# A change to a kernel

A Trainium2 kernel in Tile. Each change is traced through the code before it is run; then its result is given, and at the end why.

## The inputs

From the reference program:

~~~python
kernel_name = 'mk_gnn_resnorm_d1_gnn_r8_658456'
_drawn_inputs = setup_inputs
def setup_inputs(seed: int=0):
    np.random.seed(seed)
    _w = jnp.asarray
    def _rec_inputs():
        import jax
        import jax.numpy as jnp
        _gk = jax.random.key(seed)
        x = -0.0005121 + 1.001 * jax.random.normal(jax.random.fold_in(_gk, 1), (12500, 64), jnp.float32)
        src = jax.random.randint(jax.random.fold_in(_gk, 2), (400000,), 0, 12500, jnp.int32)
        dst = jnp.minimum((12500 * jax.random.uniform(jax.random.fold_in(_gk, 3), (400000,)) ** 2.0).astype(jnp.int32), 99999)
        _o = jnp.argsort(dst, stable=True)
        src = src[_o]
        dst = dst[_o]
        edge_attr_64 = -9.77346e-05 + 0.999888 * jax.random.normal(jax.random.fold_in(_gk, 12), (400000, 64), jnp.float32)
        return (x, src, dst, edge_attr_64)
    x, src, dst, edge_attr_64 = _rec_inputs()
    def _L0_gnn_setup():
        import jax, jax.numpy as jnp
        import numpy as np
        N_NODES = 6250
        N_EDGES = 100000
        NDIM_IN = 64
        EDIM = 64
        NDIM_OUT = 64
        key = jax.random.key(seed)
        ks = jax.random.split(key, 8)
        def xav(k, shape):
            fan_in, fan_out = (shape[0], shape[-1])
            std = np.sqrt(2.0) * np.sqrt(2.0 / (fan_in + fan_out))
            return jax.random.normal(k, shape, dtype=jnp.float32) * std
        return {'nfeats': jax.random.normal(ks[0], (N_NODES, NDIM_IN), dtype=jnp.float32), 'efeats': jax.random.normal(ks[1], (N_EDGES, EDIM), dtype=jnp.float32), 'W_ne': xav(ks[2], (NDIM_IN + EDIM, NDIM_OUT)), 'W_attn': xav(ks[3], (2 * NDIM_IN + EDIM, 1)), 'b_attn': jnp.zeros((1,), dtype=jnp.float32), 'W_out': xav(ks[4], (NDIM_IN + NDIM_OUT, NDIM_OUT)), 'src': jax.random.randint(ks[5], (N_EDGES,), 0, N_NODES, dtype=jnp.int64 if jax.config.jax_enable_x64 else jnp.int32), 'dst': jax.random.randint(ks[6], (N_EDGES,), 0, N_NODES, dtype=jnp.int64 if jax.config.jax_enable_x64 else jnp.int32)}
    _L0_gnn_all = _L0_gnn_setup()
    _L0_gnn_in = {k: v for k, v in _L0_gnn_all.items() if k in ('W_ne', 'W_attn', 'b_attn', 'W_out')}
    del _L0_gnn_all
    return {'x': x, 'src': src, 'dst': dst, 'edge_attr_64': edge_attr_64, 'L0_gnn_W_ne': _L0_gnn_in['W_ne'], 'L0_gnn_W_attn': _L0_gnn_in['W_attn'], 'L0_gnn_b_attn': _L0_gnn_in['b_attn'], 'L0_gnn_W_out': _L0_gnn_in['W_out']}
def setup_inputs(seed=0):
    import zlib
    import numpy as np
    out = dict(_drawn_inputs(seed))
    spreads = {}
    factors = {}
    for name, (base, spread) in spreads.items():
        noise = np.random.default_rng([zlib.crc32(name.encode()), seed]).standard_normal(out[name].shape)
        drawn = base * np.exp(spread * noise) if base else spread * noise
        out[name] = jnp.asarray(drawn.astype(out[name].dtype))
    for name, factor in factors.items():
        out[name] = (out[name] * factor).astype(out[name].dtype)
    return out
~~~

## The kernel

This version passes the check below. Parts that the changes do not touch are left out, as marked.

~~~python
from contextlib import ExitStack, nullcontext
import concourse.bass as bass
import concourse.tile as tile
from concourse import mybir
from concourse.bass import ds
from concourse.masks import make_identity
from concourse._compat import with_exitstack
F32 = mybir.dt.float32
I32 = mybir.dt.int32
AF = mybir.ActivationFunctionType
OP = mybir.AluOpType
AX = mybir.AxisListType
P = 128
# ... lines 14 to 21 left out
S = 48
BG = 32
BIG = 5
LOWS = 6
SG = 4
# ... lines 27 to 35 left out
EACH = max(n for _, n in LOOKS + EACHS)
CHUNKS = ((34, 1), (15, 1), (10, 1), (9, 3), (8, 1), (4, 1), (7, 1), (3, 1), (6, 1), (4, 1), (6, 1), (3, 1), (4, 2), (3, 1))
NODS = ((14, 2), (34, 3), (63, 4), (89, 5), (108, 6), (138, 7), (146, 8))
FIT = 5
# ... lines 40 to 42 left out
NOD = NODS[-1][1]
DBL = 4
HB = 4
RING = 2048
NBC = 4
LATE = 8.0
NOW = 2
HALF = 2
# ... lines 51 to 53 left out
def sorted_path(ctx, tc, x, dst, idx, edge, w_ne, w_attn, b_attn, w_out, out, flag):
    nc = tc.nc
    N, D = x.shape
    E = edge.shape[0]
    NB = (N + P - 1) // P
    NFULL = N // P
    TAIL = N - NFULL * P
# ... lines 61 to 65 left out
    const = ctx.enter_context(tc.tile_pool(name="const", bufs=1))
# ... lines 67 to 73 left out
    DG = sum(ROUNDS)
# ... lines 75 to 90 left out
    chunk_ends = {sum(chunk_sizes[:c + 1]): n for c, n in enumerate(chunk_sizes)}
# ... lines 92 to 113 left out
    for i in range(2):
        nc.vector.memset(d3s[i], N)
# ... lines 116 to 118 left out
    ends_of, pens_of, line = strip[0:1], strip[32:33], strip[64:65]
    ini = const.tile([P, 8], F32, name="ini")
    acc = const.tile([P, RING + S], F32, name="acc")
    xall = const.tile([P, NB, EW], F32, name="xall")
    table = dram.tile([NB * P, EW], F32, name="table")
    SD = (NB * P + 2 * S - 1) // S * S
    sdflat = dram.tile([SD], F32, name="sdflat")
    wins = [dram.tile([P, S], F32, name=f"wins{k}") for k in range((NG + P - 1) // P)]
# ... lines 127 to 168 left out
    tiny = loop.enter_context(tc.tile_pool(name="tiny", bufs=2))
    psum = loop.enter_context(tc.tile_pool(name="psum", bufs=2, space=bass.MemoryType.PSUM))
    def cut(bank, *widths):
        at, out_ = 0, []
        for w in widths:
            out_.append(bank[:, at:at + w])
# ... lines 175 to 178 left out
    slots, count_, alpha, win, ysum = cut(fixed, S, P, T * BG, SG * S, SG * T)
    alpha0 = alpha
    alpha = alpha.rearrange("p (t g) -> p t g", t=T)
    win = win.rearrange("p (g s) -> p g s", g=SG)
    ysum = ysum.rearrange("p (g t) -> p g t", g=SG)
# ... lines 184 to 201 left out
        at = 0
# ... lines 203 to 231 left out
    def listed(k):
        g0, G = starts[k], sizes[k]
# ... lines 234 to 238 left out
        for a in range(0, G - last, SG if k == 0 else G):
            b = min(a + (SG if k == 0 else G), G - last)
# ... lines 241 to 246 left out
        g0, G = starts[k], sizes[k]
# ... lines 248 to 257 left out
    def rows_of_part(g0):
        if g0 not in rows_at:
            rows_at[g0] = feats.tile([P, SG, T, EW + D], F32, name="zx")
        return rows_at[g0]
    def edges(g0, n):
        zx = rows_of_part(g0)
        for g in range(min(n, NG - 1 - g0)):
            nc.sync.dma_start(out=zx[:, g, :, EW:EW + D],
                              in_=edge[(g0 + g) * GE:(g0 + g + 1) * GE, :].rearrange("(p t) f -> p t f", t=T))
        if g0 + n == NG:
            nc.sync.dma_start(out=zx[0:RP, n - 1, :, EW:EW + D],
                              in_=edge[E - REST:E, :].rearrange("(p t) f -> p t f", t=T))
        return zx[:, :, :, EW:EW + D]
    column = {}
    def columns_of(k):
        column[starts[k]] = chunks.tile([1, BS], I32, name="column", bufs=4)
        nc.sync.dma_start(out=column[starts[k]][:, 0:sizes[k]], in_=columns[starts[k]:starts[k] + sizes[k]].unsqueeze(0))
    def gather(g0, n, srcs, b0, plain):
        zx = rows_of_part(g0)
        for g in range(n):
            for t in range(T):
                r = RP if g0 + g == NG - 1 else P
                at = srcs[0:r, g0 + g - b0, t:t + 1]
                nc.gpsimd.indirect_dma_start(
                    out=zx[0:r, g, t, 1:EW] if plain else zx[0:r, g, t, 0:EW], out_offset=None,
                    in_=x[:, :] if plain else table[:, :],
                    in_offset=bass.IndirectOffsetOnAxis(ap=at, axis=0))
        return zx
    fetched, early, won = {}, {}, set()
    def ahead_of(g0, n, b0):
        Sk = widths[starts.index(b0)]
        if g0 not in early and b0 == starts[-1]:
            early[g0], early[g0 + n] = edges(g0, n), edges(*follows[g0][0:2])
        ze = early.pop(g0) if g0 in early else edges(g0, n)
        wrow = tiny.tile([P, SG, S], F32, name="wrow")[:, :, 0:Sk]
        for k in range(g0 // P, (g0 + n - 1) // P + 1):
            a, b1 = max(g0, k * P), min(g0 + n, (k + 1) * P)
            by = nc.sync if b0 > DG else nc.scalar
            by.dma_start(out=wrow[:, a - g0:b1 - g0, :],
                              in_=wins[k][a - k * P:b1 - k * P, 0:Sk].unsqueeze(0).to_broadcast([P, b1 - a, Sk]))
        fetched[g0] = ze, wrow
    def rows_of(g0, n):
        assert g0 + n < NG or n == 1
        return RP if g0 + n == NG else P
    def win_ahead(g0, n, b0):
        r = rows_of(g0, n)
        Sk = widths[starts.index(b0)]
        nc.scalar.activation(win[0:r, 0:n, 0:Sk], fetched[g0][1][0:r, 0:n, :], AF.Copy)
        won.add(g0)
    def scores(g0, n, zx, drel, b0, plain):
        b = g0 - b0
        r = rows_of(g0, n)
        Sk = widths[starts.index(b0)]
        if g0 not in won:
            win_ahead(g0, n, b0)
        ze, wrow = fetched.pop(g0)
# ... lines 314 to 317 left out
        if plain:
            nc.vector.tensor_tensor(pr[:, 0:n], zx[:, 0:n, :, 1:EW],
                                    w_src.unsqueeze(1).unsqueeze(1).to_broadcast([P, n, T, D]), op=OP.mult)
            nc.vector.tensor_reduce(zx[:, 0:n, :, 0], pr[:, 0:n], axis=AX.X, op=OP.add)
        nc.vector.tensor_tensor(ysum[0:r, 0:n], ysum[0:r, 0:n], zx[0:r, 0:n, :, 0], op=OP.add)
        hot = work.tile([P, SG, T, S], BF16, name="hot", bufs=HB)[:, :, :, 0:Sk]
        nc.vector.tensor_tensor(
            hot[0:r, 0:n], slots[0:r, 0:Sk].unsqueeze(1).unsqueeze(1).to_broadcast([r, n, T, Sk]),
            drel[0:r, :, b:b + n].rearrange("p t g -> p g t").unsqueeze(3).to_broadcast([r, n, T, Sk]),
            op=OP.is_equal)
        at = pr[:, :, :, 0:Sk]
        nc.vector.tensor_tensor(at[0:r, 0:n], hot[0:r, 0:n],
                                win[0:r, 0:n, 0:Sk].unsqueeze(2).to_broadcast([r, n, T, Sk]), op=OP.mult)
        sdst = tiny.tile([P, SG, T], F32, name="sdst")
        nc.vector.tensor_reduce(sdst[0:r, 0:n], at[0:r, 0:n], axis=AX.X, op=OP.add)
        nc.vector.tensor_tensor(yraw[0:r, :, b:b + n].rearrange("p t g -> p g t"), ysum[0:r, 0:n], sdst[0:r, 0:n], op=OP.add)
        return hot
    def dense_edges(g0, n, name, by_group):
        to = work.tile([P, EACH * T, D], F32, name=name, bufs=1)
        of = edge[g0 * GE:(g0 + n) * GE, :]
# ... lines 338 to 347 left out
    def look_loads(g0, n):
        many = nodes_of(g0)
        wrow = tiny.tile([P, EACH, NOD], F32, name="wrow_d", bufs=1)[:, :, 0:many]
        for k in range(g0 // P, (g0 + n - 1) // P + 1):
            a, b = max(g0, k * P), min(g0 + n, (k + 1) * P)
            nc.sync.dma_start(out=wrow[:, a - g0:b - g0],
                              in_=wins[k][a - k * P:b - k * P, 0:many].unsqueeze(0).to_broadcast([P, b - a, many]))
        return dense_edges(g0, n, "ed", True), wrow
    def look_row(g):
        row = work.tile([P, P * T], BF16, name="low_of", bufs=1)
        nc.sync.dma_start(out=row, in_=low_rows[g:g + 1].rearrange("g p t -> g (p t)").to_broadcast([P, P * T]))
        return row
    def big():
        return work.tile([P, P, T], F32, name="big", bufs=BIG)
    def look_turn(row):
        hot = big()
        flat_ = hot.rearrange("l p t -> l (p t)")
        nc.scalar.activation(flat_, row, AF.Square, bias=p_col)
        nc.scalar.activation(flat_, flat_, AF.Relu, scale=-1.0, bias=1.0)
        return hot
    def spare():
        return psum.tile([P, SG, P], F32, name="pg", bufs=4).rearrange("p a b -> p (a b)")
    def look_products(hot, bank_):
        found = bank_[:, 0:T * NB].rearrange("p (t h) -> p t h", t=T)
        for t in range(T):
            nc.tensor.matmul(found[:, t, :], hot[:, :, t], s_src, start=True, stop=True)
        return found
    def look_rows(g0, n, loads):
        ed, wrow = loads
# ... lines 377 to 379 left out
        total = tiny.tile([P, 2, EACH, T], F32, name="total")[:, :, 0:n]
        nc.vector.tensor_tensor(pr[:, 0:n], ed[:, 0:n], w_edge.unsqueeze(1).to_broadcast([P, n, T, D]), op=OP.mult)
        nc.vector.tensor_reduce(total[:, 0], pr[:, 0:n], axis=AX.X, op=OP.add)
        at = pr[:, 0].rearrange("p t f -> p (t f)")[:, 0:n * T * many].rearrange("p (g t n) -> p g t n", g=n, n=many)
# ... lines 384 to 386 left out
        nc.vector.tensor_tensor(at, at, wrow[:, 0:n].unsqueeze(2).to_broadcast([P, n, T, many]), op=OP.mult)
# ... lines 388 to 390 left out
    def look_scores(g, found):
# ... lines 392 to 396 left out
        picked = tiny.tile([P, T], F32, name="picked")
# ... lines 398 to 400 left out
    def dense_counts(g):
        highs, lows = [], []
        wide = NB * min(FIT, nodes_of(g))
        for t in range(T):
            hi = big().rearrange("l p t -> l (p t)")[:, 0:wide]
            nc.scalar.activation(hi, places[:, 0:wide], AF.Square, bias=place[:, t, g:g + 1])
            nc.scalar.activation(hi, hi, AF.Relu, scale=-1.0, bias=1.0)
            lows.append(work.tile([P, P], F32, name="lows", bufs=LOWS))
            nc.vector.tensor_scalar(lows[t], count_, low[:, t, g:g + 1], kept[:, t, kept_at(g):kept_at(g) + 1],
                                    op0=OP.is_equal, op1=OP.mult)
            highs.append(hi)
        to = psum.tile([P, SG, P], F32, name="pg", bufs=4).rearrange("p a b -> p (a b)")[:, 0:wide]
        for t in range(T):
            nc.tensor.matmul(to, lows[t], highs[t], start=(t == 0), stop=(t == T - 1))
        more = max(0, nodes_of(g) - FIT) * NB
        assert more <= 2 * NB
        for t0 in range(0, T if more else 0, 512 // max(more, P)):
            ts = range(t0, min(t0 + 512 // max(more, P), T))
            hi = big().rearrange("l p t -> l (p t)")[:, 0:len(ts) * more].rearrange("l (t h) -> l t h", h=more)
            for i, t in enumerate(ts):
                nc.scalar.activation(hi[:, i], places[:, wide:wide + more], AF.Square, bias=place[:, t, g:g + 1])
            nc.scalar.activation(hi, hi, AF.Relu, scale=-1.0, bias=1.0)
            for i, t in enumerate(ts):
                nc.tensor.matmul(more_nodes[g % 2][:, 0:more], lows[t], hi[:, i], start=(t == 0), stop=(t == T - 1), skip_group_check=True)
        return g, to
    def dense_sum(g, to):
        _, vs = nc.values_load_multi_w_load_instructions(
            rel[0:1, g:g + 1], engines=(EngineType.DVE,), min_val=0, max_val=ND - nodes_of(g),
            skip_runtime_bounds_check_because=within)
        n = min(FIT, nodes_of(g))
        at = counts[:, :, ds(vs[0], n)]
        nc.vector.tensor_tensor(at, at, to.rearrange("p (h n) -> p h n", n=n), op=OP.add)
        more = nodes_of(g) - FIT
        if more > 0:
            at = counts[:, :, ds(vs[0] + FIT, more)]
            nc.vector.tensor_tensor(at, at, more_nodes[g % 2][:, 0:more * NB].rearrange("p (j h) -> p h j", h=NB), op=OP.add)
    def dense_keep(g, fac):
        _, vs = nc.values_load_multi_w_load_instructions(
            rel[0:1, g:g + 1], engines=(EngineType.DVE,), min_val=0, max_val=ND - nodes_of(g),
            skip_runtime_bounds_check_because=within)
        at = counts[:, :, ds(vs[0], 1)]
        nc.vector.tensor_scalar(at, at, fac, None, op0=OP.mult)
    def dense_weights(g0, n):
        many = nodes_of(g0)
        w = tiny.tile([P, WD], F32, name="wd", bufs=1)[:, 0:T * EACH * many]
# ... lines 446 to 452 left out
    def late_weights():
        many = nodes_of(DC)
        assert many == nodes_of(DG - 1) and LATER <= ROUNDS[-1] == DG - DC
        w = tiny.tile([P, WD], F32, name="wd", bufs=1)[:, 0:LATER * T * many]
# ... lines 457 to 463 left out
    def late_products(g0, n, zx, w):
        many = nodes_of(DC)
        pg = psum.tile([P, SG, P], F32, name="pg", bufs=4)[:, 0:n, 0:many]
        for g in range(n):
            for t in range(T):
                nc.tensor.matmul(pg[:, g, :], zx[:, g, t, 1:EW + D], w[:, g0 - DC + g, t, :],
                                 start=(t == 0), stop=(t == T - 1))
        return g0, n, pg
    def late_sums(g0, n, pg):
# ... lines 473 to 475 left out
        for g in range(n):
            at = accd[:, ds(vs[g], nodes_of(DC))]
            nc.vector.tensor_tensor(at, at, pg[:, g, :], op=OP.add)
# ... lines 479 to 523 left out
        at = accd[0:D, ds(node_of(g0), ND)]
        nc.vector.tensor_tensor(at, at, z, op=OP.add)
# ... lines 526 to 539 left out
        g0, G = starts[k], sizes[k]
# ... lines 541 to 546 left out
        for to, g0, n in rows_:
# ... lines 548 to 567 left out
        same = rows.tile([P, P + 1], F32, name="same", bufs=2)
        nc.scalar.activation(same, step, AF.Relu, bias=1.0)
# ... lines 570 to 583 left out
    def softmax(k, about, carry, d=None, carry_d=None):
# ... lines 585 to 591 left out
        step, same, pen = about[0:3]
# ... lines 593 to 678 left out
        for c, (i, came) in enumerate(((0, carry), (at_d, carry_d))):
# ... lines 680 to 684 left out
            part = tiny.tile([1, 1], F32, name="part")
# ... lines 686 to 704 left out
    def weights(g0, n, hot, b0):
        b = g0 - b0
        Sk = widths[starts.index(b0)]
        r = rows_of(g0, n)
        w = work.tile([P, SG, T, S], F32, name="w", bufs=4)[:, :, :, 0:Sk]
        nc.vector.tensor_tensor(
            w[0:r, 0:n], hot[0:r, 0:n],
            alpha[0:r, :, b:b + n].rearrange("p t g -> p g t").unsqueeze(3).to_broadcast([r, n, T, Sk]),
            op=OP.mult)
        return w
    def bank(k):
        return psum.tile([P, SG, P], F32, name="pg", bufs=4)[:, :, 0:widths[k]]
    def products(k, pg, zx, w, groups, r=P, n=None):
        if n:
            nc.tensor.matmul(pg[0:1, 0:n, 0:2 * T], ident[0:1, 0:1], zx[0:1, 0:n, :, EW - 1:EW + 1],
                             start=True, stop=True)
        for g in groups:
            for t in range(T):
                if k + 2 < len(sizes):
                    nc.tensor.matmul(pg[:, g, :], zx[:, g, t, 1:EW + D], w[:, g, t, :],
                                                  start=(t == 0), stop=(t == T - 1)).ins
                else:
                    for at in (0, D):
                        nc.tensor.matmul(pg[at:at + D, g, :], zx[0:r, g, t, 1 + at:1 + at + D], w[0:r, g, t, :],
                                         start=(t == 0), stop=(t == T - 1))
    def add_in(g0, n, pg, b0, fac):
        Sk = widths[starts.index(b0)]
        _, vs = nc.values_load_multi_w_load_instructions(
            column[b0][0:1, g0 - b0:g0 - b0 + n], engines=(EngineType.DVE,), min_val=0, max_val=RING - 1,
            skip_runtime_bounds_check_because=within)
        for g in range(n):
            if g == 0 and fac is not None:
                nc.vector.tensor_tensor(acc[:, 0:S], acc[:, 0:S], acc[:, RING:RING + S], op=OP.add)
                nc.vector.memset(acc[:, RING:RING + S], 0.0)
                a1 = acc[:, ds(vs[0], 1)]
                nc.vector.tensor_scalar(a1, a1, fac, None, op0=OP.mult)
            ag = acc[:, ds(vs[g], Sk)]
            nc.vector.tensor_tensor(ag, ag, pg[:, g, :], op=OP.add)
    CB = 7
    before = ExitStack()
    pre = before.enter_context(tc.tile_pool(name="pre", bufs=2))
    slots0 = pre.tile([P, S], F32, name="slots0", bufs=1)
    nc.gpsimd.iota(slots0, pattern=[[1, S]], base=0, channel_multiplier=0,
# ... lines 748 to 761 left out
    for c0 in range(0, NB, CB):
        c1 = min(c0 + CB, NB)
        f1 = min(c1, NFULL)
        xt = xall[:, c0:c1, :]
        if c1 > NFULL:
            nc.vector.memset(xt[:, NFULL - c0:NB - c0, :], 0.0)
            nc.sync.dma_start(out=xt[0:TAIL, NFULL - c0, 1:EW], in_=x[NFULL * P:N, :])
# ... lines 769 to 772 left out
        xts.append(xt)
# ... lines 774 to 778 left out
    for a, b in halves:
        ids.append(pre.tile([P, P, 2 * T], I32, name=f"ids{a}", bufs=1)[0:b - a])
# ... lines 781 to 785 left out
    wks = [counts.rearrange("p h n -> p (h n)")[:, k * S:(k + 1) * S] for k in range(NW)]
# ... lines 787 to 791 left out
    with before:
        def window(k):
            nc.gpsimd.indirect_dma_start(
                out=wks[k], out_offset=None, in_=sdflat.rearrange("(r s) -> r s", s=S),
# ... lines 796 to 810 left out
        with tc.manual_schedule(engines={EngineType.DVE, EngineType.Pool, EngineType.Activation, EngineType.PE, EngineType.SP}):
            lots0 = [(g0, SG) for g0 in range(DG, DG + sizes[0], SG)]
# ... lines 813 to 816 left out
            psd = psum.tile([P, SG, P], F32, name="pg", bufs=4)[0:NB, 0, :]
# ... lines 818 to 830 left out
            pwt = psum.tile([P, SG, P], F32, name="pg", bufs=4)
# ... lines 832 to 843 left out
            for g0 in range(0, NG, 3 * P):
                n = min(3 * P, NG - g0)
                pb = psum.tile([P, SG, P], F32, name="pg", bufs=4).rearrange("p k n -> p (k n)")
# ... lines 847 to 883 left out
            for c, (a, b) in enumerate(((starts[1], DG), (DG, begins[-2]))):
# ... lines 885 to 888 left out
    work = loop.enter_context(tc.tile_pool(name="work", bufs=2))
    rows = loop.enter_context(tc.tile_pool(name="rows", bufs=1))
    with tc.issue_after(last_of_front):
        nc.vector.memset(acc, 0.0)
    def late_of(k):
        nc.vector.tensor_scalar(lates[:, k:k + 1], d0b[:, starts[k] + sizes[k] - 1:starts[k] + sizes[k]],
                                float(S - RING - zeroed[-1] * P), None, op0=OP.add)
    def raised():
        worst = tiny.tile([P, 4], F32, name="worst")
        bad = tiny.tile([P, 4], F32, name="bad")
        for i, (col, op) in enumerate(((fars, OP.max), (ups, OP.max), (lates, OP.max), (earlies, OP.min))):
# ... lines 900 to 902 left out
        pbad = psum.tile([P, SG, P], F32, name="pg", bufs=4)[0:1, 0, 0:4]
        nc.tensor.matmul(pbad, ones_col, bad, start=True, stop=True)
        some = tiny.tile([1, 1], F32, name="some")
        nc.vector.tensor_reduce(some, pbad, axis=AX.X, op=OP.max)
        nc.vector.tensor_scalar(some, some, 1.0, None, op0=OP.min)
        nc.vector.tensor_copy(flag, some)
    def size_of(c0):
        return min(NBC, NB - c0)
    def sums_of(c0, j):
        a0 = c0 * P % RING + j * P
        return acc[:, a0:a0 + P] if c0 else accd[:, j * P:(j + 1) * P]
    def finish0(c0):
        pxt = psum.tile([P, NBC, P], F32, name="pg", bufs=4)
        for j in range(size_of(c0)):
            nc.tensor.transpose(pxt[0:D, j, :], xall[:, c0 + j, 1:EW], ident)
        return c0, pxt
    def finish1(c0, pxt):
        n = size_of(c0)
        assert n % 2 == 0
        xtt = work.tile([P, NBC // 2, P], F32, name="xtt", bufs=2)
        for h in range(2):
            nc.scalar.activation(xtt[h * D:(h + 1) * D, 0:n // 2, :],
                                 pxt[0:D, 0:n, :].rearrange("p (j h) q -> p h j q", h=2)[:, h], AF.Copy)
        return c0, xtt
    def x_part(c0, xtt, po, opens):
        for j in range(0, size_of(c0), 2):
            nc.tensor.matmul(po[:, j:j + 2, :], xtt[:, j // 2, :], twice, start=opens and j == 0, stop=False,
                             skip_group_check=True)
    def unwrap(c0):
        if c0 and c0 * P % RING == 0:
            nc.vector.tensor_tensor(acc[:, 0:S], acc[:, 0:S], acc[:, RING:RING + S], op=OP.add)
            if c0 * P + RING < N:
                nc.vector.memset(acc[:, RING:RING + S], 0.0)
    def front(c0, xtt, po, opens):
        x_part(c0, xtt, po, opens)
        return c0, po
    def behind_front(c0, po):
        unwrap(c0)
        for j in range(size_of(c0)):
# ... lines 942 to 944 left out
    def finish2(c0, xtt):
        n = size_of(c0)
        unwrap(c0)
        po = psum.tile([P, NBC, P], F32, name="pg", bufs=4)[:, 0:n, 0:D]
        x_part(c0, xtt, po, True)
# ... lines 950 to 954 left out
        if c0:
            cleaned.append(c0 + n)
        return c0, po
    def centred(c0, po):
        n = size_of(c0)
        nf = min(n, NFULL - c0)
# ... lines 961 to 964 left out
        if c0 and c0 * P + RING < N:
            nc.vector.memset(acc[:, a0:a0 + n * P], 0.0)
        if c0:
            zeroed.append(c0 + n)
        nc.vector.scalar_tensor_tensor(po, po, 0.0, xall[:, c0:c0 + n, 1:EW], op0=OP.max, op1=OP.add)
        mean = tiny.tile([P, NBC], F32, name="mean")[:, 0:n]
        nc.vector.tensor_reduce(mean, po, axis=AX.X, op=OP.add)
        yo = work.tile([P, NBC, D], F32, name="yo", bufs=2)
        nc.vector.scalar_tensor_tensor(yo[:, 0:n, :], mean.unsqueeze(2).to_broadcast([P, n, D]), -1.0 / D, po, op0=OP.mult, op1=OP.add)
        sq = feats.tile([P, EACH, T, D], F32, name="pr", bufs=1)[:, 0]
        nc.scalar.activation(sq[:, 0:n, :], yo[:, 0:n, :], AF.Square)
        return c0, yo, sq, tiny.tile([P, NBC], F32, name="var")[:, 0:n]
    def spread_of(c0, yo, sq, var):
# ... lines 978 to 994 stand in the diff
        scaled(*parts_, more=more)
    cleaned, zeroed = [0], [0]
    due = [[] for _ in sizes]
    k = 0
    for c0 in range(DBL, NB, NBC):
        share = min(1.0, (c0 + size_of(c0)) * P / N) ** 0.5
        need = E * share + LATE * (E * share * (1.0 - share)) ** 0.5 + GE / 4
        while k + 1 < len(sizes) and starts[k + 1] * GE < need:
            k += 1
        due[k].append(c0)
    with loop:
        carry = None
        done = []
        lots = [[(g0, min(SG, b0 + G - g0)) for g0 in range(b0, b0 + G, SG)] for b0, G in zip(starts, sizes)]
        for k, parts in enumerate(ENDS, len(sizes) - len(ENDS)):
            lots[k] = [(starts[k] + sum(parts[:i]), n) for i, n in enumerate(parts)]
        flat = [(g0, n, b0) for b0, lot in zip(starts, lots) for g0, n in lot]
        follows = {flat[i][0]: flat[i + 1] for i in range(len(flat) - 1)}
        sums = []
        def add_up(most=SG * BG):
            while sums and most:
                g0, n, pg, b0, fac = sums.pop(0)
                add_in(g0, n, pg, b0, fac)
                most -= 1
                k = starts.index(b0)
                if g0 + n == b0 + sizes[k]:
                    done.extend(due[k])
        later, behind = [], []
        def some_products():
            if later:
                k, g0, n, zx, w, b0, fac, g, pg = later[0]
                pg = bank(k) if pg is None else pg
                upto = min(n, g + SG // 2)
                products(k, pg, zx, w, range(g, upto), n=n if g == 0 else None)
                later[0][7:] = [upto, pg]
                if upto == n:
                    later.pop(0)
                    behind.append((g0, n, pg, b0, fac))
        looks, counting, open_counts = list(range(DG)), [], []
        seen, dense_carry, resolved_at, at_rest = [], None, None, []
        joined = None
        loads = rows_again = None
        def alike(todo, ends_=chunk_ends, each=each_of):
            n = 0
            while n < min(each(todo[0]) if todo else 0, len(todo)) and not (n and todo[n] in edges_) and not (n and todo[n] in ends_):
                n += 1
            return [todo.pop(0) for _ in range(n)]
# ... lines 1042 to 1049 left out
                return end.value
        with tc.manual_schedule(engines={EngineType.PE, EngineType.DVE, EngineType.Activation, EngineType.SP, EngineType.Pool}):
            ready, turns = {}, []
            resting, batch_looks, batch_counts = None, [], []
            for k in range(2):
                columns_of(k)
                as_floats(k, lists[k])
                ready[k] = slots_of(k)
            about = between(0)
# ... lines 1059 to 1065 stand in the diff
                b0 = starts[k]
                final = k + 1 == len(sizes)
                srcs, drel = lists.pop(k), ready.pop(k)
# ... lines 1069 to 1075 stand in the diff
                if k:
                    joined = resting
                    batch_looks = alike(looks, (), look_of)
                    batch_counts = alike(counting)
                    if batch_looks and batch_looks[-1] + 1 in begins:
                        at_rest.append(round_of(batch_looks[-1]))
                    resting = at_rest.pop(0) if at_rest and joined is None and len(alike(list(counting))) == len(counting) else None
                    assert resting is None or resting + 1 < DB or cleaned[-1] >= 2 * NBC
                if k + 1 < len(sizes):
                    neighbours(k + 1, resting)
                tiles = [ahead.pop(0) if ahead else gather(g0, n, srcs, b0, k == 0) for g0, n in lots[k][:3]]
                parts = []
                after, picked_ = None, False
                for i, (g0, n) in enumerate(lots[k]):
                    if i == 3:
                        tiles.append(ahead.pop(0) if ahead else
                                     gather(g0, n, srcs, b0, k == 0))
                        if final:
                            late_parts = []
                            for g in range(DC, DG, SG):
                                m = min(SG, DG - g)
# ... lines 1097 to 1104 stand in the diff
                    if joined is not None and i == 0:
                        nc.scalar.activation(yraw[:, :, DO:DO + ROUNDS[joined]], y_dense[:, :, kept_at(begins[joined]):kept_at(begins[joined]) + ROUNDS[joined]], AF.Copy)
                    if k == 0 and i == len(lots[k]) - 1:
                        for j in range(SOON, NW):
                            m = min(P, NG - j * P)
                            nc.sync.dma_start(out=wins[j][0:m, :], in_=wks[j][0:m])
                    if final and i == 1 and open_:
                        spread_of(*open_)
                    if i == 3 and len(batch_counts) > 4:
                        if opened:
                            opened = node_pick(*opened)
                            picked_ = True
# ... lines 1117 to 1125 stand in the diff
                        if more:
                            as_floats(k + 2, lists[k + 2])
                        if k + 1 < len(sizes):
                            after = between(k + 1)
                    if i == 0:
                        pairs = spare() if chunk_of is not None else None
                        if edges_of or batch_looks or chunk_of is not None:
                            shared = spare()
# ... lines 1134 to 1141 stand in the diff
                            rows_ahead.append(look_row(batch_looks[i + 1]))
                    if k and i == 1 and batch_looks:
                        seen.append((batch_looks[0], look_products(turns.pop(0), shared)))
                    if k == 1 and i == 1:
# ... lines 1146 to 1158 stand in the diff
                        finish3(*open_)
                        open_ = None
                    if i == 0:
                        about = lines_of(*about)
                        if turned_x:
                            ready_x, turned_x = finish1(*turned_x), None
                        if due[k] and not final:
                            nc.vector.tensor_scalar(earlies[:, k:k + 1], d0b[:, starts[k + 1]:starts[k + 1] + 1],
                                                    -float((due[k][-1] + size_of(due[k][-1])) * P), None, op0=OP.add)
                    if final and i == 1:
                        fronts = [front(*ready_x, pps[:, 0:NBC * D].rearrange("p (j d) -> p j d", d=D), True)]
                        c0 = ready_x[0] + NBC
                        assert NB - NBC // 2 <= c0 < NB
                        x1 = finish1(*finish0(c0))
                        fronts.append(front(*x1, pps[:, 3 * P:512].rearrange("p (j d) -> p j d", d=D), False))
                        x0 = finish1(*finish0(0))
                node_z = None
                def dense_step(n):
                    nonlocal opened, summed, resolved_at, node_z
                    if n == 1 and final:
                        late_of(k)
                        raised()
                    if n == 0 and opened and not picked_:
                        opened = node_pick(*opened)
                    if n == 0 and summed:
                        edge_sum(*summed)
                        summed = None
                    if seen:
                        look_scores(*seen.pop(0))
                    if n in (0, 3):
                        while open_counts:
                            dense_sum(*open_counts.pop(0))
                    if n > 1 and behind:
                        sums.append(behind.pop(0))
                    add_up(1)
                    for half in range(2 if n == 0 else 1):
                        if later:
# ... lines 1196 to 1203 left out
                    if n + 1 < len(batch_looks):
                        if n:
                            turns.append(look_turn(rows_ahead.pop(0)))
                            if n + 2 < len(batch_looks):
                                rows_ahead.append(look_row(batch_looks[n + 2]))
                        seen.append((batch_looks[n + 1], look_products(turns.pop(0), spare())))
                    if n > 1:
                        for g in batch_counts[-2:-1] if n == 2 and len(batch_counts) > 2 else batch_counts[1:][-1:] if n == 3 else ():
                            open_counts.append(dense_counts(g))
                fac, joint, carry, carry_d = drawn(softmax(k, about, carry, joined, dense_carry if joined is not None else None), dense_step)
                if fac_d is not None and k > fac_at[1]:
                    at = node_of(fac_at[0])
                    for a1 in (accd[:, ds(at, 1)], acce[:, ds(at, 1)]):
                        nc.vector.tensor_scalar(a1, a1, fac_d, None, op0=OP.mult)
                    fac_d = None
                if joined is not None:
                    d, dense_carry = joined, carry_d
                    nc.scalar.activation(kept[:, :, kept_at(begins[d]):kept_at(begins[d]) + ROUNDS[d]], alpha[:, :, DO:DO + ROUNDS[d]], AF.Copy)
                    if joint is not None:
                        assert fac_d is None
                        fac_d = tiny.tile([P, 1], F32, name="fac_c", bufs=1)
                        nc.scalar.activation(fac_d, joint, AF.Copy)
                        fac_at = (begins[d], k)
# ... lines 1227 to 1232 stand in the diff
                    lasts = [(g0, n, zx, weights(g0, n, hot, b0)) for g0, n, zx, hot in parts]
                    if open_:
                        scaled(*open_)
                        open_ = None
                while seen:
                    look_scores(*seen.pop(0))
                assert not final or not open_counts
                if final:
                    for part in late_parts:
                        late_sums(*part)
                sums.extend(behind)
                behind.clear()
                if final:
                    for i, (g0, n, zx, w) in enumerate(lasts):
                        pg = bank(k)
                        products(k, pg, zx, w, range(n), rows_of(g0, n), n)
                        sums.append((g0, n, pg, b0, fac if i == 0 else None))
                    break
                add_up()
                edges_of = chunk_of = None
                if batch_counts:
                    edges_of = (batch_counts[0], len(batch_counts), rows_again,
                                dense_weights(batch_counts[0], len(batch_counts)))
                    if batch_counts[-1] + 1 in chunk_ends:
                        chunk_of = batch_counts[-1] + 1 - chunk_ends[batch_counts[-1] + 1]
                if after:
                    about = after
                    at_ends(*about)
                if done and ready_x:
                    assert done.pop(0) == ready_x[0]
                    open_, ready_x = finish2(*ready_x), None
# ... lines 1264 to 1283 stand in the diff
            add_up()
            assert done == [c0 for c0, _ in fronts] and open_ is None
            for part in fronts:
                behind_front(*part)
            fronts.append(finish2(*x0))
        for part in fronts:
            finish3(*part, more=False)
def general_path(ctx, tc, x, dst, idx, edge, w_ne, w_attn, b_attn, w_out, out):
    nc = tc.nc
    N, D = x.shape
    E = edge.shape[0]
    NB = (N + P - 1) // P
    NFULL = N // P
    TAIL = N - NFULL * P
# ... lines 1298 to 1300 left out
    AW = D + RW
    const = ctx.enter_context(tc.tile_pool(name="const", bufs=1))
# ... lines 1303 to 1315 left out
    part = const.tile([P, 1], F32, name="part")
    nc.gpsimd.iota(part, pattern=[[0, 1]], base=0, channel_multiplier=1,
# ... lines 1318 to 1322 left out
    nc.vector.tensor_scalar(negslot, part, -FAR, None, op0=OP.mult)
    blk_col = const.tile([P, 1], F32, name="blk_col")
    nc.vector.tensor_scalar(blk_col, part, -float(NB), None, op0=OP.add)
# ... lines 1326 to 1332 left out
    nc.vector.memset(xt[:, NFULL:NB, :], 0.0)
    nc.vector.memset(xt[:, :, D + 1:D + 2], 1.0)
    CB = 14
    with tc.tile_pool(name="pre", bufs=2) as pre:
        for c0 in range(0, NB, CB):
            c1 = min(c0 + CB, NB)
            f1 = min(c1, NFULL)
# ... lines 1340 to 1344 left out
            if c1 > NFULL:
                nc.sync.dma_start(out=xt[0:TAIL, NFULL, 0:D], in_=x[NFULL * P:N, :])
# ... lines 1347 to 1363 left out
    with tc.tile_pool(name="rng", bufs=1) as rng, \
            tc.tile_pool(name="rngp", bufs=1, space=bass.MemoryType.PSUM) as rngp:
# ... lines 1366 to 1390 left out
        nc.vector.tensor_scalar(lo, part, float(P), None, op0=OP.mult)
        nc.vector.tensor_scalar(hi, part, float(P), float(P - 1), op0=OP.mult, op1=OP.add)
# ... lines 1393 to 1432 left out
    work = ctx.enter_context(tc.tile_pool(name="work", bufs=2))
    tiny = ctx.enter_context(tc.tile_pool(name="tiny", bufs=4))
    def entries(psum, to):
        hit = tiny.tile([P, NSLOT], F32, name="hit")
# ... lines 1437 to 1441 left out
        grp = tiny.tile([1, NSLOT], F32, name="grp")
# ... lines 1443 to 1460 left out
    def scores(psum, i):
# ... lines 1462 to 1464 left out
        dcol = tiny.tile([P, T], F32, name="dcol")
# ... lines 1466 to 1501 left out
    def weights(psum, pd, low):
        w = work.tile([P, T, P], F32, name="w")
        nc.vector.tensor_tensor(w, pd, low, op=OP.max)
        pw = psum.tile([P, T, P], F32, name="pw")
        for t in range(T):
            nc.tensor.transpose(pw[:, t, :], w[:, t, :], ident)
        wt = work.tile([P, T, P], F32, name="wt")
        nc.scalar.activation(wt, pw, AF.Copy)
        return wt
    def sums(psum, i, b, corr, wt):
        pg = psum.tile([P, AW], F32, name="pg", bufs=1)
# ... lines 1513 to 1517 left out
        nc.vector.scalar_tensor_tensor(ab, ab, corr, pg, op0=OP.mult, op1=OP.add)
    with tc.tile_pool(name="psum", bufs=2, space=bass.MemoryType.PSUM) as psum:
# ... lines 1520 to 1547 left out
    with tc.tile_pool(name="fin", bufs=2) as fin, \
            tc.tile_pool(name="finp", bufs=2, space=bass.MemoryType.PSUM) as finp:
        NBC = 4
        for c0 in range(0, NB, NBC):
# ... lines 1552 to 1560 left out
            pxt = finp.tile([D, NBC, P], F32, name="pxt")
# ... lines 1562 to 1566 left out
            xtt = fin.tile([D, NBC, P], F32, name="xtt")
# ... lines 1568 to 1626 left out
def _groups(src, dst):
# ... lines 1628 to 1632 left out
    parts = [np.concatenate([rows(src), rows(dst)], axis=2)]
    if n > full * GE:
        held = np.full(full * GE - (n - GE), -1, dst.dtype)
        last = np.concatenate([held, dst[full * GE:]])
        parts.append(np.concatenate([src[n - GE:].reshape(1, P, T), last.reshape(1, P, T)], axis=2))
    return np.ascontiguousarray(np.concatenate(parts, axis=0))
def kernel(x, src, dst, edge_attr_64, L0_gnn_W_ne, L0_gnn_W_attn, L0_gnn_b_attn, L0_gnn_W_out):
# ... lines 1640 to 1655 left out
    for name, a in arrays.items():
        a = np.ascontiguousarray(a)
        maps[f"in_{name}_dram"] = a
        args.append(nc.dram_tensor(f"in_{name}_dram", a.shape, mybir.dt.from_np(a.dtype),
                                   kind="ExternalInput").ap())
    args.append(nc.dram_tensor("out_0_dram", arrays["x"].shape, F32, kind="ExternalOutput").ap())
# ... lines 1662 to 1665 left out
~~~

## The check

Each version is built for the chip and then run in the instruction-level simulator with its race detector on. The run must end, and the outputs must be finite and agree with the reference within bounds. A version can fail by a data race, a semaphore race, a deadlock, NaN or inf, wrong values, a read of memory that it has not written, or a refusal by the build. The simulator fills memory that was never written with NaN and refuses most reads of bytes that still belong to an earlier tile. Tile gives a tile its slot at its first write; tiles of one tag take their slots in the order in which the code first writes them, while other ready work may be reordered; a deadlock over slots is found when the kernel is built. The race detector takes semaphore waits and drains, with what follows from them, as order. Queue order serves between TensorE's matmuls and transposes, except in the row-tile case below; on another engine it does not order a compute instruction's write after an earlier compute instruction's read, whatever the distance. It also counts as data races, when nothing orders them, two engines on one PSUM bank and 32-partition quadrant, reads included; two matmuls from different row tiles of one tiling mode into one bank and quadrant; and two Pool instructions in which different Q7 cores both read or both write the same 16 partitions, the cores being counted from each operand's start partition. A wait on an engine's compute instruction covers its earlier compute instructions. Most reads of SBUF or PSUM bytes last written under another tensor's name are refused, padding included.

## Change 1, to the kernel above

~~~diff
--- before.py
+++ after.py
@@ -978,17 +978,25 @@
         nc.vector.tensor_reduce(var, sq[:, 0:size_of(c0), :], axis=AX.X, op=OP.add)
     def scaled(c0, yo, sq, var, more=False):
         n = size_of(c0)
-        nf = min(n, NFULL - c0)
         nc.scalar.activation(var, var, AF.Sqrt, scale=1.0 / D, bias=eps_col)
         if more:
             nc.scalar.activation(scrap_row[:, 0:1], ones_col[0:1, :], AF.Exp)
         nc.vector.reciprocal(var, var)
         nc.vector.tensor_tensor(yo[:, 0:n, :], yo[:, 0:n, :], var.unsqueeze(2).to_broadcast([P, n, D]), op=OP.mult)
-        if nf:
-            nc.sync.dma_start(out=out[c0 * P:(c0 + nf) * P, :].rearrange("(b p) f -> p b f", p=P),
-                              in_=yo[:, 0:nf, :])
-        if n > nf:
-            nc.scalar.dma_start(out=out[NFULL * P:N, :], in_=yo[0:TAIL, n - 1, :])
+        unstored.append((c0, yo))
+        if not more:
+            stored()
+    unstored = []
+    def stored():
+        while unstored:
+            c0, yo = unstored.pop(0)
+            n = size_of(c0)
+            nf = min(n, NFULL - c0)
+            if nf:
+                nc.sync.dma_start(out=out[c0 * P:(c0 + nf) * P, :].rearrange("(b p) f -> p b f", p=P),
+                                  in_=yo[:, 0:nf, :])
+            if n > nf:
+                nc.scalar.dma_start(out=out[NFULL * P:N, :], in_=yo[0:TAIL, n - 1, :])
     def finish3(c0, po, more=True):
         parts_ = centred(c0, po)
         spread_of(*parts_)
@@ -1059,7 +1067,8 @@
             at_ends(*about)
             for k in range(SOON):
                 nc.scalar.dma_start(out=wins[k], in_=wks[k])
-            ahead_of(*flat[0])
+            for part in flat[:2]:
+                ahead_of(*part)
             turned_x, ready_x, open_ = finish0(DBL), None, None
             edges_of = chunk_of = opened = fac_d = summed = shared = None
             for k, G in enumerate(sizes):
@@ -1069,7 +1078,6 @@
                 more = k + 2 < len(sizes)
                 if more:
                     lists[k + 2] = listed(k + 2)
-                    columns_of(k + 2)
                 elif not final:
                     late_list = chunks.tile([P, BS, 2 * T], I32, name="srcs", bufs=3)
                     nc.sync.dma_start(out=late_list[:, 0:LATER], in_=idx[DC:DG].rearrange("g p c -> p g c"))
@@ -1097,8 +1105,9 @@
                                 edges(g, m)
                                 late_parts.append((g, m, gather(g, m, late_list, DC, False)))
                             late_w = late_weights()
-                    if g0 in follows and not (final and i == 1):
-                        ahead_of(*follows[g0])
+                    place_ = flat.index((g0, n, b0))
+                    if place_ + 2 < len(flat):
+                        ahead_of(*flat[place_ + 2])
                     if k and i == 0 and batch_looks:
                         loads = look_loads(batch_looks[0], len(batch_looks))
                         rows_ahead = [look_row(batch_looks[0])]
@@ -1117,9 +1126,12 @@
                         while open_counts:
                             dense_sum(*open_counts.pop(0))
                         open_counts.append(dense_counts(batch_counts[2]))
+                    if k and i == 1 and (batch_looks or batch_counts or joined is not None):
+                        add_up()
+                    if k and i in (1, 2):
+                        for g in batch_counts[i - 1:i] if i == 1 or len(batch_counts) > 3 else ():
+                            open_counts.append(dense_counts(g))
                     hot = scores(g0, n, tiles[i], drel, b0, k == 0)
-                    if final and i == 0:
-                        ahead_of(*flat[flat.index((g0, n, b0)) + 2])
                     if i + 1 < len(lots[k]):
                         win_ahead(*follows[g0])
                     if i == (0 if final else 1):
@@ -1134,8 +1146,6 @@
                         if edges_of:
                             summed = edge_products(*edges_of, shared)
                     parts.append((g0, n, tiles[i], hot))
-                    if k and i == 1 and (batch_looks or batch_counts or joined is not None):
-                        add_up()
                     if k and i < min(2, len(batch_looks)):
                         turns.append(look_turn(rows_ahead.pop(0)))
                         if i + 1 < len(batch_looks):
@@ -1146,13 +1156,14 @@
                         nc.vector.memset(counts, 0.0)
                     if k and i == 2 and batch_looks:
                         look_rows(batch_looks[0], len(batch_looks), loads)
-                    if k and i in (1, 2):
-                        for g in batch_counts[i - 1:i] if i == 1 or len(batch_counts) > 3 else ():
-                            open_counts.append(dense_counts(g))
                     if i == 1 and pairs is not None:
                         opened = node_products(chunk_of, pairs)
                     if i == 3 and batch_counts:
                         rows_again = dense_edges(batch_counts[0], len(batch_counts), "ep", False)
+                    if i == 3:
+                        stored()
+                        if more:
+                            columns_of(k + 2)
                     if final and i == 0 and open_:
                         open_ = centred(*open_)
                     elif open_ and i == (0 if chunk_of is not None else 1) and not final:
@@ -1227,6 +1238,14 @@
                     counting.extend(range(begins[d], min(begins[d + 1], DC)))
                 while later:
                     some_products()
+                firsts = []
+                if not final:
+                    for i, (g0, n, zx, hot) in enumerate(parts[:NOW]):
+                        w = weights(g0, n, hot, b0)
+                        pg = bank(k)
+                        for a in range(0, n, HALF):
+                            products(k, pg, zx, w, range(a, min(a + HALF, n)), n=None if a else n)
+                        firsts.append((g0, n, pg, b0, fac if i == 0 else None))
                 if final:
                     late_parts = [late_products(*part, late_w) for part in late_parts]
                     nc.scalar.activation(scrap_row[:, 0:1], ones_col[0:1, :], AF.Sqrt)
@@ -1264,20 +1283,13 @@
                 if not ready_x and cleaned[-1] < NB:
                     turned_x = finish0(cleaned[-1])
                 late_of(k)
-                for i, (g0, n, zx, hot) in enumerate(parts):
-                    w = weights(g0, n, hot, b0)
-                    if i == 0:
-                        while open_counts:
-                            dense_sum(*open_counts.pop(0))
-                        if fac_d is not None and fac_at[1] == k and fac_at[0] not in chunk_ends:
-                            dense_keep(fac_at[0], fac_d)
-                    if i < NOW:
-                        pg = bank(k)
-                        for a in range(0, n, HALF):
-                            products(k, pg, zx, w, range(a, min(a + HALF, n)), n=None if a else n)
-                        sums.append((g0, n, pg, b0, fac if i == 0 else None))
-                    else:
-                        later.append([k, g0, n, zx, w, b0, None, 0, None])
+                for g0, n, zx, hot in parts[NOW:]:
+                    later.append([k, g0, n, zx, weights(g0, n, hot, b0), b0, None, 0, None])
+                while open_counts:
+                    dense_sum(*open_counts.pop(0))
+                if fac_d is not None and fac_at[1] == k and fac_at[0] not in chunk_ends:
+                    dense_keep(fac_at[0], fac_d)
+                sums.extend(firsts)
                 if more:
                     ready[k + 2] = slots_of(k + 2)
             assert resolved_at is not None and not (looks or counting or edges_of or summed)
~~~

### Trace

**Step 1. The hunks.**
- `scaled`: the output store moves into `stored()`, through the list `unstored`. It reads `yo` (tag in `work`, `bufs=2`) later than before.
- Prologue: `ahead_of` is called for `flat[0]` and `flat[1]` instead of `flat[0]` alone. It touches `zx` and `wrow`.
- `columns_of(k + 2)` moves from the chunk head to `i == 3` (tag `column`, `bufs=4`).
- `ahead_of(*follows[g0])` becomes `ahead_of(*flat[place_ + 2])`, before `scores`. The special call after `scores` for `final and i == 0` goes.
- `add_up()` and `dense_counts` move ahead of `scores` (`sums`, `pg` banks).
- `stored()` and `columns_of` are added at `i == 3`.
- The first `NOW = 2` lots get weights and products earlier, into `firsts` (tag `pg`, `bufs=4`).
- The tail loop handles only `parts[NOW:]`, then `dense_sum`, `dense_keep`, `sums.extend(firsts)`.

**Step 2. `stored()`.** Can a `yo` be overwritten before its store, or never be stored? In a non-final chunk `finish3(*open_)` runs with `more=True` and appends. A chunk with an iteration `i == 3` stores there. The printed chunk head gathers `lots[k][:3]` and appends one more tile at `i == 3`, so four lots is the largest case. At most one `open_` is finished per chunk, and two `yo` slots exist. The final-chunk call `scaled(*open_)` has `more=False`, which flushes the list, as does each trailing `finish3(*part, more=False)`. The local `c0`, `n` and `nf` are recomputed, so the indices match the removed lines. No block is lost.

**Step 3. `columns_of` later.** `column[starts[k+2]]` is read by `add_in` for chunk k+2, well after chunk k's `i == 3`. Chunks 0 and 1 are loaded by `for k in range(2)`. If a chunk had fewer than four lots while `more` holds, the load would be missed and `column[b0]` would raise a Python error. The sizes are in left-out lines, so this stays undecided.

**Step 4. `wrow`: how many are alive?** The tile is `tiny.tile([P, SG, S], F32, name="wrow")`, with no `bufs` override, and `tiny` is opened with `bufs=2`. So there are two slots. The writer is the DMA in `ahead_of`; the only printed reader is `win_ahead`, `nc.scalar.activation(win[0:r, 0:n, 0:Sk], fetched[g0][1][0:r, 0:n, :], AF.Copy)`.

Before the change: the prologue writes wrow(0). At chunk 0, i=0, wrow(1) takes the second slot. Then `scores` calls `win_ahead(0)`, since nothing is in `won`, and `win_ahead(1)` follows it. At i=1, wrow(2) takes the first slot, whose reader stands earlier. Every third write comes after the read that frees it. The old final-chunk pair (`not (final and i == 1)` and the call after `scores`) kept the same order.

After the change: the prologue writes wrow(0) into slot A and wrow(1) into slot B. At chunk 0, i=0, `place_ = 0`, and `ahead_of(*flat[2])` runs before `scores(g0, ...)`. It needs a third `wrow`, so it needs slot A. Slot A is freed only by `win_ahead(0)`, which stands later, inside `scores`.

**Step 5. Does an earlier `win_ahead(0)` exist?** The printed callers are `scores` (`if g0 not in won`) and `win_ahead(*follows[g0])` under `i + 1 < len(lots[k])`. Neither precedes the first `ahead_of(*flat[2])`. The lines between the loop head and that call are printed and contain none.

**Step 6. Which queue carries the third write?** In `ahead_of`, `by = nc.sync if b0 > DG else nc.scalar`. For chunk 0, `lots0` runs over `range(DG, DG + sizes[0], SG)`, so `starts[0] = DG`, and `b0 > DG` is false. The DMA is issued by `nc.scalar`, the engine that must run `win_ahead(0)`. The surrounding block is `tc.manual_schedule(engines={... Activation, SP ...})`, which on its face keeps the written order on Activation. Then:
- the ACT queue reaches the DMA for wrow(2), which waits for slot A;
- slot A waits for the `win_ahead(0)` activation;
- that activation stands behind the DMA on the same ACT queue.

The Trainium skill's DMA page says that a DMA's semaphore wait happens on the issuing sequencer before dispatch, so the instruction behind it cannot pass. The cycle closes. It assumes lot 2 lies in chunk 0; `if k == 0 and i == len(lots[k]) - 1` and the four-lot pattern suit that, though `sizes[0]` is left out.

**Step 7. Later chunks.** For k ≥ 1, at i=0, lot 0 has not been won either, so the third `wrow` again precedes its slot's reader. There the DMA is on SP and the reader on ACT. ACT needs wrow(0), already loaded, so SP merely stalls. At i=1, `win_ahead(1)` ran at the end of i=0, so the slot is free. Only the ACT-issued case closes on itself.

**Step 8. `zx`.** Edges now go two lots ahead, so at i=3 two tiles of the next chunk are held beside four current ones and the two in `later`. The count of `feats` is in a left-out line; no finding rests on it.

**Step 9. `pg` banks.** `firsts` holds two of four `pg` slots, through `finish2`'s `po` and `finish0`'s `pxt`, until `add_up()` at i=1. That makes four; `pairs` and `shared` then wait for `centred` and `finish1` at i=0. The old loop took the same two banks slightly later. While `firsts` is formed, `behind` may still hold banks whose `add_up` comes after it, which tightens the pool and is a second possible slot stall. Left-out lines keep it open.

**Step 10. Values.** `fac` is drawn before `firsts`, and `sums.extend(firsts)` still follows the `add_up()` of older sums, so the addition order holds. `weights` uses `alpha` after softmax in both places.

**Step 11. Forecast.** The first fault met is the `wrow` cycle at chunk 0, i=0: two slots, three live tiles, with the freeing read behind the waiting DMA on the Activation queue. It would be found at the build as a slot deadlock. The `pg` pressure ranks below it. The forecast is a deadlock.

Verdict before the run: it deadlocks (chance of passing: 7 in 100).

### Result

The version deadlocked.

~~~text
DeadlockException: Deadlock detected!
Tile wrow_732 (needed by I-733, InstDMACopy from kernel.py::296) is waiting for a slot of tag 'wrow' (without tag= or offset=, a tile's tag is its name) of pool 'tiny' (bufs=2); all of that tag's slots are held by wrow_713, wrow_715.
If the tiles on a line above must be live at the same time, raise bufs= for their tag or give some of them another tag.
  line 1674, in kernel: with tile.TileContext(nc) as tc:
~~~

## Trying a fix

Steps 4 to 6 already found this fault. `wrow_732`, written by the `InstDMACopy` I-733 at line 296, is the third `wrow`, from `ahead_of(*flat[2])`. `wrow_713` and `wrow_715` hold both slots of `tiny`. The read that frees one must precede that call.

~~~diff
--- before.py
+++ after.py
@@ -1106,4 +1106,6 @@
                                 late_parts.append((g, m, gather(g, m, late_list, DC, False)))
                             late_w = late_weights()
+                    if g0 not in won:
+                        win_ahead(g0, n, b0)
                     place_ = flat.index((g0, n, b0))
                     if place_ + 2 < len(flat):
~~~

The current lot's `wrow` is read before the fetch of the lot two places on, so two slots suffice at every chunk start as well. `scores` skips its own call through `won`, and no space is added. Remaining risk lies in the deeper fetch: one more `zx` is held in `feats`, whose count is left out, and `firsts` holds two of four `pg` banks earlier. Either could show a second slot deadlock, but passing is likelier. Chance of passing: 66 in 100.

The patched version passed the check.

The run confirms that the `wrow` cycle is gone and that neither the `zx` nor the `pg` risk stops these inputs; it was not run on a chip. The patch cures the fault for the check and keeps two-lot prefetch. It puts a chunk's third-lot `wrow` load behind its first lot's `win` copy, which two slots require anyway; that lot's edge loads are issued on SP before the `wrow` load and do not wait for that copy. "The read that frees one must precede that call" is too strong: a third slot, if there is room for it, would also break this cycle. The `zx` count was left out.

## Why change 1 failed

The rule is that tiles of one tag share its `bufs` slots, as the message shows, and a new tile waits for the last use of the one whose slot it takes. That wait closes into a cycle when the last use stands behind the new write on one engine in a manual schedule. Before the change chunk 0 prefetched only one lot ahead, so lot 0's read came before the third write.

On a chip. The build stops while the instructions are being ordered, so no program exists and nothing reaches a chip.

The trace in hindsight. Steps 4 to 6 decided it, and they hold. The result confirms the tag, pool and count.

Step 9 understates the move in "The old loop took the same two banks slightly later": the old loop called `bank(k)` after the `add_up()` that empties `sums`, and after `finish2` and `finish0`, while `firsts` takes them before. The patched version leaves that order unchanged and passes, so the feared `pg` stall does not block the build.

Steps 3, 6 and 8 leaned on left-out lines: the sizes and the count of `feats`. The doubts of Steps 3 and 8 are settled for these inputs, since the patched version keeps `columns_of` at `i == 3` and the lookahead of two.

To carry over. When a prefetch is deepened by one, recount the live tiles of every tag the prefetch helper writes, `wrow` as well as `zx`, at the first trip, against `bufs`. Check whether the read that frees a slot stands behind the new write on the same engine, or behind other work that waits for that write.
